# Normalised two-layer block: RWKV mixing, gated layer, rotary attention, top-two expert MLP

A Trainium2 kernel in raw Bass, and a series of changes to it. Each change is traced through the code, then its result is given.

The kernel takes 2048 tokens of 128 channels through four residual sublayers; raw semaphores order the five engines, and most working buffers share one SBUF tensor, `ARENA`. In attention the tensor engine runs `scores` and `weigh` over `VS`, `KS` and `QS`, while the sync engine loads stacks and the scalar engine supplies the exponentials counted by `exp_done`. In the expert layer the gpsimd engine gathers 39 tiles of 128 rows into the `XG` slots and scatters results from the `YG` slots. For each tile the tensor engine turns the rows, the vector engine copies them to `XC`, and gate, up and down matmuls follow in a software pipeline, with SiLU and the final scaling on the scalar engine. Counting semaphores such as `x_turned`, `silu_done`, `tile_scaled` and the per-slot `gathered` and `written` carry each tile from one engine to the next.

## The inputs

The reference program's inputs, by name, type and shape:

~~~text
L0_attn_x: float32 [2, 1024, 128]
L0_attn_w: float32 [128]
L0_attn_u: float32 [128]
L0_attn_rk: float32 [128]
L0_attn_rv: float32 [128]
L0_attn_rr: float32 [128]
L0_attn_crk: float32 [128]
L0_attn_crr: float32 [128]
L0_attn_Wk: float32 [128, 128]
L0_attn_Wv: float32 [128, 128]
L0_attn_Wr: float32 [128, 128]
L0_attn_Wck: float32 [512, 128]
L0_attn_Wcv: float32 [128, 512]
L0_attn_Wcr: float32 [128, 128]
L0_attn_ln1_g: float32 [128]
L0_attn_ln1_b: float32 [128]
L0_attn_ln2_g: float32 [128]
L0_attn_ln2_b: float32 [128]
L0_ffn_wf: float32 [128, 128]
L0_ffn_uf: float32 [128, 128]
L0_ffn_bf: float32 [128]
L0_ffn_wi: float32 [128, 128]
L0_ffn_ui: float32 [128, 128]
L0_ffn_bi: float32 [128]
L0_ffn_wc: float32 [128, 128]
L0_ffn_uc: float32 [128, 128]
L0_ffn_bc: float32 [128]
L0_ffn_wo: float32 [128, 128]
L0_ffn_uo: float32 [128, 128]
L0_ffn_bo: float32 [128]
L0_ffn_in_c: float32 [128]
L1_attn_Wq: float32 [128, 128]
L1_attn_bq: float32 [128]
L1_attn_Wk: float32 [128, 128]
L1_attn_bk: float32 [128]
L1_attn_Wv: float32 [128, 128]
L1_attn_bv: float32 [128]
L1_attn_Wo: float32 [128, 128]
L1_attn_bo: float32 [128]
L1_ffn_w_router: float32 [8, 128]
L1_ffn_w_gate: float32 [8, 352, 128]
L1_ffn_w_up: float32 [8, 352, 128]
L1_ffn_w_down: float32 [8, 128, 352]
~~~

## The kernel

This version passes the check below. Parts that the changes do not touch are left out, as marked.

~~~python
from contextlib import ExitStack
import concourse.bass as bass
from concourse import mybir
ALU = mybir.AluOpType
ACT = mybir.ActivationFunctionType
AXX = mybir.AxisListType.X
F32 = mybir.dt.float32
BF16 = mybir.dt.bfloat16
I32 = mybir.dt.int32
U32 = mybir.dt.uint32
B, T, C = 2, 1024, 128
P = 128
NT = B * T // P
TB = T // P
CH = 512
NCH = B * T // CH
QPB = T // CH
TPC = CH // P
H, D = 16, 8
HG = 4
NG = H // HG
E, FI = 8, 352
FIP = 384
NF = FIP // P
LN_EPS = 1e-5
NEG = -1e38
SCALE = float(D) ** -0.5
BLOCKS = ["wk", "wv", "wr", "wcr", "wck0", "wck1", "wck2", "wck3", "wcv0", "wcv1", "wcv2", "wcv3", "ident",
          "wf", "wi", "wc", "uf", "ui", "uc", "wo", "uo", "aq", "aqr", "ak", "akr", "av", "ao", "row0",
          "ones", "tri", "iota", "slots"]
VECS = ["w", "u", "rk", "rv", "rr", "crk", "crr", "g1", "b1", "g2", "b2", "bf", "bi", "bc", "in_c",
        "bq", "bqr", "bk", "bkr"]
ROWS = ["bo", "bv", "bao"]
Q_PART = (0, 0, 0, 1, 1, 2)
K_PART = (0, 1, 2, 0, 1, 0)
NP6 = len(Q_PART)
STK = D * NP6
NPT = 8
GROUPS = B * NG
UNITS = TB * HG
NPAIR = 2 * B * T
NS = (NPAIR + E * (P - 1)) // P
NSP = 40
NX = 4
MROW = 96
def sandwich_kernel(nc, x_in, wt_in, vec_in, rows_in, cos_in, sin_in, wg_in, wu_in, wd_in, wrt_in, out):
    ctx = ExitStack()
    with ctx:
        def sb(name, shape, dt=F32):
            return ctx.enter_context(nc.sbuf_tensor(name, shape, dt))
        sems = {}
        def S(name):
            if name not in sems:
                sems[name] = ctx.enter_context(nc.semaphore(name))
            return sems[name]
        X = sb("X", [P, NT, C])
        XN = sb("XN", [P, NT, C])
        TM = sb("TM", [P, NT, C])
        CT = sb("CT", [P, B * T])
        XS = sb("XS", [P, B, T + 1])
        WT = sb("WT", [P, len(BLOCKS) * P])
        VEC = sb("VEC", [P, len(VECS)])
        ROW = sb("ROW", [P, len(ROWS) * P])
        OMV = sb("OMV", [P, 8])
        WMA = sb("WMA", [P, 8 * P])
        WMB = sb("WMB", [P, 8 * P])
        COS = sb("COS", [P, T])
        SIN = sb("SIN", [P, T])
        WG = sb("WG", [P, E, FI])
        WU = sb("WU", [P, E, FI])
        WD = sb("WD", [P, E, NF, C])
        WRT = sb("WRT", [P, E])
        ST = sb("ST", [P, NT, 6])
        MV = sb("MV", [P, NT, 2])
        RS = sb("RS", [P, NT])
        RS2 = sb("RS2", [P, NT])
        NV = sb("NV", [P, NT])
        NI = sb("NI", [P, NT], I32)
        ND = sb("ND", [P, NT])
        GB0 = sb("GB0", [P, 4])
        ARENA = sb("ARENA", [P, 96 * 256])
        ps01 = [ctx.enter_context(nc.psum_tensor(f"bank{i}", [P, CH], F32)) for i in range(2)]
        PSP = [ctx.enter_context(nc.psum_tensor(f"banks{2 + 2 * i}", [P, 2 * CH], F32)) for i in range(2)]
        ps67 = [ctx.enter_context(nc.psum_tensor(f"bank{6 + i}", [P, CH], F32)) for i in range(2)]
        PS = [p[:, :] for p in PSP]
        bank = [ps01[0][:, :], ps01[1][:, :], PSP[0][:, 0:CH], PSP[0][:, CH:], PSP[1][:, 0:CH], PSP[1][:, CH:],
                ps67[0][:, :], ps67[1][:, :]]
        def blk(name):
            k = BLOCKS.index(name)
            return WT[:, k * P:(k + 1) * P]
        def vec(name):
            k = VECS.index(name)
            return VEC[:, k:k + 1]
        def row(name):
            k = ROWS.index(name)
            return ROW[:, k * P:(k + 1) * P]
        ident = blk("ident")
        def arena(kib, n, dt=F32):
            v = ARENA[:, kib * 256:kib * 256 + n]
            return v
        Kc = [arena(0 + 4 * b, T) for b in range(B)]
        Vc = [arena(8 + 4 * b, T) for b in range(B)]
        SR = [arena(16 + 4 * b, T) for b in range(B)]
        DD = [arena(24 + 4 * b, T) for b in range(B)]
        EA = [arena(32 + 4 * b, T) for b in range(B)]
        EB = [arena(40 + 4 * b, T) for b in range(B)]
        MM = [arena(48 + 5 * b, T + 1) for b in range(B)]
        SS = [arena(58 + 5 * b, T + 1) for b in range(B)]
        AA = [arena(68 + 5 * b, T + 1) for b in range(B)]
        SG = [arena(78 + 4 * b, T) for b in range(B)]
        RL = [arena(86 + 2 * k, CH) for k in range(4)]
        KC = [arena(2 * k, CH) for k in range(8)]
        SCR = [arena(24 + 2 * k, CH) for k in range(2)]
        OUT1 = arena(32, B * T).rearrange("p (i c) -> p i c", c=C)
        FG = [arena(0 + 2 * k, CH) for k in range(4)]
        IGT = [arena(8 + 2 * k, CH) for k in range(4)]
        GG = [arena(16 + 2 * k, CH) for k in range(4)]
        CST = [arena(24 + 4 * k, T) for k in range(2)]
        HH = arena(40, B * T).rearrange("p (i c) -> p i c", c=C)
        VS = ARENA[:, 0:32 * 256].rearrange("p (i h e) -> p i h e", h=H, e=32)
        PT = [arena(32 + 4 * k, T) for k in range(NPT)]
        RT1 = [arena(48 + 2 * k, CH) for k in range(2)]
        RT2 = [arena(52 + 2 * k, CH) for k in range(2)]
        PARTS = [ARENA[:, (56 + 3 * k) * 256:(59 + 3 * k) * 256].bitcast(BF16).rearrange("p (s t) -> p s t", s=3)
                 for k in range(2)]
        QS = ARENA[:, 64 * 256:80 * 256].bitcast(BF16).rearrange("p (s h t) -> p s h t", s=2, h=HG)
        KS = ARENA[:, 80 * 256:96 * 256].bitcast(BF16).rearrange("p (s h t) -> p s h t", s=2, h=HG)
        OT = XN
        OE = XS[:, :, :].rearrange("p b t -> p (b t)")[:, 0:T]
        IDB = sb("IDB", [P, P], BF16)
        MX = sb("MX", [P, HG * TB, QPB])
        MQ = sb("MQ", [P, HG * TB])
        MR = sb("MR", [P, HG * TB])
        M3 = sb("M3", [P, 3, HG * TB], BF16)
        M3T = sb("M3T", [3 * HG * TB, P], BF16)
        RDEN = sb("RDEN", [P, QPB, TPC, HG])
        QD = nc.dram_tensor("q_stacks", (P, NP6, B * T), BF16, kind="Internal").ap()
        KD = nc.dram_tensor("k_stacks", (P, NP6, B * T), BF16, kind="Internal").ap()
        SL = [arena(0 + 2 * k, FI) for k in range(2)]
        HB = [arena(4 + 2 * k, FIP) for k in range(2)]
        HT = [arena(8 + 2 * k, FIP) for k in range(2)]
        XG = [ARENA[:, (12 * 256 + k * P):(12 * 256 + (k + 1) * P)] for k in range(NX)]
        YG = [ARENA[:, (16 * 256 + k * P):(16 * 256 + (k + 1) * P)] for k in range(NX)]
        XC = [ARENA[:, (14 * 256 + k * P):(14 * 256 + (k + 1) * P)] for k in range(2)]
        LOH = arena(20, 2 * NT * P).rearrange("p (n q) -> p n q", q=P)
        HOH = arena(46, 2 * NT * NSP).rearrange("p (n t) -> p n t", t=NSP)
        HVAL = arena(36, 2 * NT * 2 * NSP).rearrange("p (n t) -> p n t", t=2 * NSP)
        YK = [arena(52 + 8 * k, B * T // 2 * 2).rearrange("p (i c) -> p i c", c=C) for k in range(2)]
        LG = arena(84, NT * E).rearrange("p (i e) -> p i e", e=E)
        TOP = arena(85, NT * 8).rearrange("p (i e) -> p i e", e=8)
        TIX = arena(86, NT * 8).bitcast(U32).rearrange("p (i e) -> p i e", e=8)
        TIF = sb("TIF", [P, 2, NT])
        W12 = sb("W12", [P, 2, NT])
        CHO = arena(72, 2 * NT * E).rearrange("p (k i e) -> p k i e", i=NT, e=E)
        CHS = arena(73, NT * E).rearrange("p (i e) -> p i e", e=E)
        TOT = arena(74, NT * E).rearrange("p (e i) -> p e i", i=NT)
        CUM = arena(75, NT * E).rearrange("p (e i) -> p e i", i=NT)
        BASE = arena(76, NT * E).rearrange("p (i e) -> p i e", e=E)
        PPOS = arena(77, 2 * NT * E).rearrange("p (n e) -> p n e", e=E)
        EXC = arena(78, NSP * E).rearrange("p (t e) -> p t e", e=E)
        NE, TE, TEC, OFF = (ARENA[:, 80 * 256 + k * E:80 * 256 + (k + 1) * E] for k in range(4))
        NEI = ARENA[:, 80 * 256 + 4 * E:80 * 256 + 5 * E].bitcast(I32)
        small = [ARENA[:, 81 * 256 + k * NSP:81 * 256 + (k + 1) * NSP] for k in range(12)]
        POS, LOF, HIF = (v[:, 0:2 * NT] for v in small[0:3])
        POSI, LOI, HII = (v[:, 0:2 * NT].bitcast(I32) for v in small[3:6])
        PAIR, EMPTY, SLOTW = small[6:9]
        EXT = small[9]
        GIX = sb("GIX", [P, NSP], U32)
        SIX = sb("SIX", [P, NSP], U32)
        EXI = sb("EXI", [P, NSP], I32)
        XD = nc.dram_tensor("moe_in", (B * T, C), F32, kind="Internal").ap()
        YD = nc.dram_tensor("moe_out", (NPAIR + NSP * P, C), F32, kind="Internal").ap()
        def side_work(g):
            at = [[] for _ in range(UNITS)]
            if g + 1 < GROUPS:
                todo = [("scores", g + 1, j, qt, kk) for j in range(HG) for qt in range(TB) for kk in range(QPB)]
                last = 26
                for k, op in enumerate(todo):
                    at[k * last // len(todo)].append(op)
                at[29].append(("maxima", g + 1))
            if g >= 1:
                at[9].append(("output", g - 1, 0))
                at[10].append(("output", g - 1, 1))
            return at
        FIRST_SIDE = [("scores", 0, j, qt, kk) for j in range(HG) for qt in range(TB) for kk in range(QPB)]
        FIRST_SIDE += [("maxima", 0)]
        LAST_SIDE = [("output", GROUPS - 1, 0), ("output", GROUPS - 1, 1)]
        every = FIRST_SIDE + [op for g in range(GROUPS) for ops in side_work(g) for op in ops] + LAST_SIDE
        side_at = {op: k for k, op in enumerate(every)}
        block = ctx.enter_context(nc.Block())
        class Steps:
            def __init__(self, eng, name):
                self.eng, self.sem, self.n = eng, S(name), 0
            def __call__(self, ins):
                ins.then_inc(self.sem, 1)
                self.n += 1
            def sync(self):
                self.eng.wait_ge(self.sem, self.n)
        @block.sync
        def _(sp):
            xv = x_in.rearrange("b (i p) c -> b p i c", p=P)
            n0 = BLOCKS.index("wf") * P
            sp.dma_start(X[:, 0:TB, :], xv[0]).then_inc(S("x_loaded0"), 16)
            sp.dma_start(VEC[:, :], vec_in).then_inc(S("vec_loaded"), 16)
            sp.dma_start(WT[:, 0:n0], wt_in[:, 0:n0]).then_inc(S("w1_loaded"), 16)
            sp.dma_start(X[:, TB:NT, :], xv[1]).then_inc(S("x_loaded1"), 16)
            sp.dma_start(WT[:, n0:], wt_in[:, n0:]).then_inc(S("w2_loaded"), 16)
            sp.dma_start(ROW[:, :], rows_in).then_inc(S("w2_loaded"), 16)
            sp.dma_start(COS[:, :], cos_in).then_inc(S("rope_loaded"), 16)
            sp.dma_start(SIN[:, :], sin_in).then_inc(S("rope_loaded"), 16)
            sp.dma_start(WG[:, :, :], wg_in).then_inc(S("moe_loaded"), 16)
            sp.dma_start(WU[:, :, :], wu_in).then_inc(S("moe_loaded"), 16)
            sp.dma_start(WD[:, :, :, :], wd_in).then_inc(S("moe_loaded"), 16)
            sp.dma_start(WRT[:, :], wrt_in).then_inc(S("moe_loaded"), 16)
# ... lines 215 to 227 left out
            def load_stacks(g):
                b, h0, slot = g // NG, g % NG * HG, g % 2
                ts = slice(b * T, (b + 1) * T)
                for dst, src in ((QS, QD), (KS, KD)):
                    v = src.rearrange("(h d) s t -> h (d s) t", d=D)[h0:h0 + HG, :, ts].rearrange("h r t -> r h t")
                    sp.dma_start(dst[0:STK, slot, :, :], v).then_inc(S(f"stacks_loaded{slot}"), 16)
            def place_maxima(g):
                sp.wait_ge(S("side_used"), side_at[("maxima", g)] + 1)
                for k in range(3):
                    dst = QS[MROW + k:MROW + k + 1, g % 2, :, :].rearrange("p h (t q) -> p (h t) q", q=P)
                    sp.dma_start(dst, M3T[k * HG * TB:(k + 1) * HG * TB, :]).then_inc(S("maxima_placed"), 16)
            sp.wait_ge(S("stacks_cleared"), 1)
            for k in range(2):
                sp.wait_ge(S(f"parts_stored{k}"), 48 * NCH)
            load_stacks(0)
            load_stacks(1)
            place_maxima(0)
            for g in range(GROUPS):
                if g + 1 < GROUPS:
                    place_maxima(g + 1)
                if g + 2 < GROUPS:
                    sp.wait_ge(S("scores_filled"), UNITS * (g + 1))
                    load_stacks(g + 2)
            xd = XD.rearrange("(i p) c -> p i c", p=P)
            for b in range(B):
                sp.wait_ge(S(f"m_in_ready{b}"), 1)
                sp.dma_start(xd[:, b * TB:(b + 1) * TB, :], TM[:, b * TB:(b + 1) * TB, :]).then_inc(S("m_stored"), 16)
            for k in range(NX):
                sp.wait_ge(S(f"written{k}"), 16 * len(range(k, NS, NX)))
            yd = YD[0:NPAIR, :].rearrange("(k i p) c -> k p i c", k=2, p=P)
            for b in range(B):
                ts = slice(b * TB, (b + 1) * TB)
                for k in range(2):
                    sp.dma_start(YK[k][:, ts, :], yd[k][:, ts, :]).then_inc(S(f"y_loaded{b}"), 16)
            ov = out.rearrange("b (i p) c -> b p i c", p=P)
            for b in range(B):
                sp.wait_ge(S(f"x_done{b}"), 1)
                sp.dma_start(ov[b], X[:, b * TB:(b + 1) * TB, :]).then_inc(S("out_stored"), 16)
            sp.wait_ge(S("out_stored"), 32)
        @block.gpsimd
        def _(pool):
            st = Steps(pool, "pool_steps")
            st(pool.memset(XS[:, :, 0:1], 0.0))
            for b in range(B):
                st(pool.memset(MM[b][:, 0:1], NEG))
                st(pool.memset(SS[b][:, 0:1], 1.0))
                last = pool.memset(AA[b][:, 0:1], 0.0)
                if b == B - 1:
                    last.then_inc(S("scan_starts_set"), 1)
                else:
                    st(last)
            pool.wait_ge(S("vec_loaded"), 16)
            pool.wait_ge(S("w1_loaded"), 16)
            for k, name in enumerate(("rk", "rv", "rr", "crr", "crk")):
                st(pool.tensor_scalar(OMV[:, k:k + 1], vec(name), -1.0, 1.0, ALU.mult, ALU.add))
            st.sync()
            for k, name in enumerate(("rk", "rv", "rr", "crr")):
                pool.tensor_scalar(WMA[:, k * P:(k + 1) * P], WT[:, k * P:(k + 1) * P], vec(name), None, ALU.mult)
                pool.tensor_scalar(WMB[:, k * P:(k + 1) * P], WT[:, k * P:(k + 1) * P], OMV[:, k:k + 1], None,
                                   ALU.mult).then_inc(S("mix_scaled"), 1)
            pool.tensor_scalar(WMA[:, 4 * P:8 * P], WT[:, 4 * P:8 * P], vec("crk"), None, ALU.mult)
            pool.tensor_scalar(WMB[:, 4 * P:8 * P], WT[:, 4 * P:8 * P], OMV[:, 4:5], None,
                               ALU.mult).then_inc(S("mix_scaled"), 1)
            pool.wait_ge(S("w1_loaded"), 16)
            pool.tensor_copy(IDB[:, :], ident).then_inc(S("ident_bf16"), 1)
            pool.wait_ge(S("kc_ready"), 4 * NCH)
            st(pool.memset(ARENA[:, 64 * 256:96 * 256], 0.0))
            st.sync()
            pool.memset(KS[MROW:MROW + 3, :, :, :], 1.0).then_inc(S("stacks_cleared"), 1)
            pool.wait_ge(S("stacks_cleared"), 1)
            pool.wait_ge(S("h_filled"), NCH)
            st(pool.memset(ARENA[:, 0:32 * 256], 0.0))
            st.sync()
            pool.memset(VS[:, :, :, D:D + 1], 1.0).then_inc(S("v_cleared"), 1)
            pool.wait_ge(S("m_stored"), 32)
            pool.wait_ge(S("slots_ready"), 1)
            for s in range(NS + NX - 1):
                if s < NS:
                    if s >= NX:
                        pool.wait_ge(S("x_turned"), s - NX + 1)
                    pool.indirect_dma_start(XG[s % NX], None, XD, bass.IndirectOffsetOnAxis(GIX[:, s:s + 1], 0))\
                        .then_inc(S(f"gathered{s % NX}"), 16)
                if s >= NX - 1:
                    t = s - NX + 1
                    pool.wait_ge(S("tile_scaled"), t + 1)
                    pool.indirect_dma_start(YD, bass.IndirectOffsetOnAxis(SIX[:, t:t + 1], 0), YG[t % NX], None)\
                        .then_inc(S(f"written{t % NX}"), 16)
        @block.vector
        def _(dve):
            st = Steps(dve, "dve_steps")
            def stats(tiles, src):
                for i in tiles:
                    st(dve.bn_stats(ST[:, i, :], src(i)))
                st.sync()
                for i in tiles:
                    st(dve.bn_aggr(MV[:, i, :], ST[:, i, :]))
                st.sync()
            def rsqrt(dst, var, tiles):
                lo, hi = tiles[0], tiles[-1] + 1
                v, g, d, y = NV[:, lo:hi], NI[:, lo:hi], ND[:, lo:hi], dst[:, lo:hi]
                st(dve.tensor_scalar(v, var, LN_EPS, None, ALU.add))
                st.sync()
                st(dve.tensor_scalar(g, v.bitcast(I32), 1, None, ALU.logical_shift_right))
                st.sync()
                st(dve.tensor_scalar(y.bitcast(I32), g, -1.0, float(0x5F3759DF), ALU.mult, ALU.add))
                st.sync()
                for _ in range(3):
                    st(dve.tensor_tensor(d, y, y, ALU.mult))
                    st.sync()
                    st(dve.scalar_tensor_tensor(out=d, in0=d, scalar=-0.5, in1=v, op0=ALU.mult, op1=ALU.mult))
                    st.sync()
                    st(dve.scalar_tensor_tensor(out=y, in0=d, scalar=1.5, in1=y, op0=ALU.add, op1=ALU.mult))
                    st.sync()
            def var_of(tiles):
                return MV[:, tiles[0]:tiles[-1] + 1, 1]
            def scaled(tiles, dst, src, r, sem=None):
                for i in tiles:
                    ins = dve.tensor_scalar(dst(i), src(i), MV[:, i, 0:1], r[:, i:i + 1], ALU.subtract, ALU.mult)
                    if sem and i == tiles[-1]:
                        ins.then_inc(S(sem), 1)
                    else:
                        st(ins)
            def tm(i):
                return TM[:, i, :]
            def xt(i):
                return X[:, i, :]
            def add_ln(b, src, nxt):
                tiles = range(b * TB, (b + 1) * TB)
                stats(tiles, src)
                rsqrt(RS, var_of(tiles), tiles)
                scaled(tiles, tm, src, RS)
                st.sync()
                ins = dve.tensor_tensor(X[:, tiles[0]:tiles[-1] + 1, :], X[:, tiles[0]:tiles[-1] + 1, :],
                                        TM[:, tiles[0]:tiles[-1] + 1, :], ALU.add)
                if nxt is None:
                    ins.then_inc(S(f"x_done{b}"), 1)
                    return
                st(ins)
                st.sync()
                stats(tiles, xt)
                rsqrt(RS, var_of(tiles), tiles)
                scaled(tiles, tm, xt, RS, nxt)
            for b in range(B):
                tiles = range(b * TB, (b + 1) * TB)
                dve.wait_ge(S(f"x_loaded{b}"), 16)
                stats(tiles, xt)
                rsqrt(RS, var_of(tiles), tiles)
                r1, r2 = RS[:, tiles[0]:tiles[-1] + 1], RS2[:, tiles[0]:tiles[-1] + 1]
                nd = ND[:, tiles[0]:tiles[-1] + 1]
                st(dve.tensor_tensor(nd, r1, r1, ALU.mult))
                st.sync()
                st(dve.tensor_tensor(nd, nd, var_of(tiles), ALU.mult))
                st.sync()
                rsqrt(RS2, nd, tiles)
# ... lines 382 to 433 left out
            def mix_out(c):
                dve.wait_ge(S("cr_sigmoid"), c + 1)
                dve.wait_ge(S("vc_ready"), c + 1)
                o = OUT1[:, c * TPC:(c + 1) * TPC, :]
                dve.tensor_tensor(o, SCR[c % 2].rearrange("p (i c) -> p i c", c=C),
                                  bank[4 + c % 2][:, :].rearrange("p (i c) -> p i c", c=C), ALU.mult)\
                   .then_inc(S("vc_used"), 1)
                dve.wait_ge(S("vc_used"), c + 1)
                st(dve.tensor_tensor(o, o, XN[:, c * TPC:(c + 1) * TPC, :], ALU.add))
# ... lines 443 to 642 left out
            dve.tensor_scalar(GIX[:, :].bitcast(I32), GIX[:, :].bitcast(I32), B * T - 1, None, ALU.bitwise_and)\
               .then_inc(S("slots_ready"), 1)
            for s in range(NS + 1):
                if s < NS:
                    dve.wait_ge(S("x_turned"), s + 1)
                    if s >= 2:
                        dve.wait_ge(S("up_filled"), s - 1)
                    dve.tensor_copy(XC[s % 2], bank[s % 2][:, FIP:]).then_inc(S("xc_ready"), 1)
                if s >= 1:
                    t = s - 1
                    dve.wait_ge(S("silu_done"), t + 1)
                    dve.wait_ge(S("up_filled"), t + 1)
                    if t >= 2:
# ... lines 656 to 665 left out
        def _(act):
# ... lines 667 to 771 left out
            for b in range(B):
                act.wait_ge(S("logit_gap"), b + 1)
                ts = slice(b * TB, (b + 1) * TB)
                act.activation(W12[:, 1, ts], W12[:, 1, ts], ACT.Exp).then_inc(S("gap_exp"), 1)
            for s in range(NS + 2):
                if s < NS:
                    act.wait_ge(S("gate_filled"), s + 1)
                    if s >= 2:
                        act.wait_ge(S("hidden_ready"), s - 1)
                    act.activation(SL[s % 2], bank[s % 2][:, 0:FI], ACT.Silu).then_inc(S("silu_done"), 1)
                if 1 <= s <= NS:
                    t = s - 1
                    act.wait_ge(S("h_turned"), t + 1)
# ... lines 785 to 787 left out
                if s >= 2:
                    t = s - 2
                    act.wait_ge(S("down_done"), t + 1)
                    if t >= NX:
                        act.wait_ge(S(f"written{t % NX}"), 16 * (t // NX))
                    act.activation(YG[t % NX], bank[6 + t % 2][:, 0:P], ACT.Identity,
                                   scale=SLOTW[:, t:t + 1]).then_inc(S("tile_scaled"), 1)
        @block.tensor
        def _(pe):
            def transposes(src, c, dst, sem):
                for j in range(TPC):
                    ins = pe.transpose(dst[:, j * P:(j + 1) * P], src(c * TPC + j), ident)
                ins.then_inc(S(sem), 1)
            def tm(i):
                return TM[:, i, :]
# ... lines 803 to 855 left out
            def kc_out(c):
                pe.wait_ge(S("kc_ready"), 4 * c + 4)
                if c >= 2:
                    pe.wait_ge(S("vc_used"), c - 1)
                for i in range(TPC):
                    for j in range(4):
                        ins = pe.matmul(bank[4 + c % 2][:, i * P:(i + 1) * P], KC[(4 * c + j) % 8][:, i * P:(i + 1) * P],
                                        blk(f"wcv{j}"), start=j == 0, stop=j == 3)
                ins.then_inc(S("vc_ready"), 1)
# ... lines 865 to 905 left out
            def qk_in(c):
                pe.wait_ge(S("a_evacuated"), c + 1)
                for k, name in enumerate(("aq", "aqr", "ak", "akr")):
                    m = 4 * c + k
                    if m >= 8:
                        pe.wait_ge(S("qk_used"), m - 7)
                    pe.matmul(bank[m % 8][:, :], blk(name), CT[:, c * CH:(c + 1) * CH], start=True, stop=True)\
                      .then_inc(S("qk_filled"), 1)
# ... lines 914 to 955 left out
            def scores(u):
                g, kt, j = u // UNITS, u % UNITS // HG, u % HG
                if u % UNITS == 0:
                    pe.wait_ge(S("maxima_placed"), 48 * (g + 1))
                if u >= 2:
                    pe.wait_ge(S("exp_done"), u - 1)
                for q in range(QPB):
                    ins = pe.matmul(PS[u % 2][:, q * CH:(q + 1) * CH], KS[:, g % 2, j, kt * P:(kt + 1) * P],
                                    QS[:, g % 2, j, q * CH:(q + 1) * CH], start=True, stop=True)
                ins.then_inc(S("scores_filled"), 1)
            def weigh(k):
                g, kt = k // TB, k % TB
                pe.wait_ge(S("exp_done"), HG * (k + 1))
                if kt == 0 and g >= 1:
                    pe.wait_ge(S("o_evacuated"), QPB * g)
                for q in range(QPB):
                    for j in range(HG):
                        ins = pe.matmul(bank[6 + q][32 * j:32 * (j + 1), :],
                                        VS[:, g // NG * TB + kt, g % NG * HG + j, :],
                                        PT[(HG * k + j) % NPT][:, q * CH:(q + 1) * CH],
                                        start=kt == 0, stop=kt == TB - 1)
                ins.then_inc(S("av_steps"), 1)
            for op in FIRST_SIDE:
                side(op)
            for g in range(GROUPS):
                work = side_work(g)
                for v in range(UNITS):
                    u = g * UNITS + v
                    scores(u)
                    for op in work[v]:
                        side(op)
                    if u % HG == HG - 1 and u >= HG:
                        weigh(u // HG - 1)
            weigh(GROUPS * TB - 1)
            for op in LAST_SIDE:
                side(op)
            pe.wait_ge(S("side_used"), len(every))
            pe.wait_ge(S("exp_done"), GROUPS * UNITS)
            for c in range(NCH):
                transposes(lambda i: OT[:, i, :], c, bank[c], "o_transposed")
            for c in range(NCH):
                pe.wait_ge(S("ot_evacuated"), c + 1)
                for i in range(TPC):
                    o = bank[4 + c][:, i * P:(i + 1) * P]
                    pe.matmul(o, blk("row0"), row("bao"), start=True, stop=False)
                    ins = pe.matmul(o, CT[:, c * CH + i * P:c * CH + (i + 1) * P], blk("ao"), start=False, stop=True)
                ins.then_inc(S("proj_filled"), 1)
            pe.wait_ge(S("moe_loaded"), 64)
            for b in range(B):
                pe.wait_ge(S(f"m_in_ready{b}"), 1)
                for q in range(QPB):
                    transposes(tm, QPB * b + q, bank[QPB * b + q], "m_transposed")
            for b in range(B):
                pe.wait_ge(S("m_evacuated"), NCH)
                for i in range(b * TB, (b + 1) * TB):
                    ins = pe.matmul(bank[b][:, (i % TB) * E:(i % TB + 1) * E], CT[:, i * P:(i + 1) * P], WRT[:, :],
                                    start=True, stop=True)
                ins.then_inc(S("router_filled"), 1)
            pe.wait_ge(S("choices_ready"), B)
            chosen = CHS.rearrange("p i e -> p (i e)")
            pe.matmul(bank[2][:, 0:NT * E], blk("tri"), chosen, start=True, stop=True)
            pe.matmul(bank[3][:, 0:NT * E], blk("ones"), chosen, start=True, stop=True).then_inc(S("counts_filled"), 1)
            for n in range(2 * NT):
                if n % (NT // 2) == 0:
                    pe.wait_ge(S("onehots_ready"), n // (NT // 2) + 1)
                ins = pe.matmul(bank[4][:, 0:2 * NSP], LOH[:, n, :], HVAL[:, n, :], start=n == 0, stop=n == 2 * NT - 1)
            ins.then_inc(S("table_filled"), 1)
            def turn_x(t):
                pe.wait_ge(S(f"gathered{t % NX}"), 16 * (t // NX + 1))
                if t >= 2:
                    pe.wait_ge(S("silu_done"), t - 1)
                pe.transpose(bank[t % 2][:, FIP:], XG[t % NX], ident).then_inc(S("x_turned"), 1)
            turn_x(0)
            for s in range(NS + 2):
                if s < NS:
                    e = pe.value_load(EXI[0:1, s:s + 1], min_val=0, max_val=E - 1)
                    pe.wait_ge(S("xc_ready"), s + 1)
                    pe.matmul(bank[s % 2][:, 0:FI], XC[s % 2], WG[:, :, :].rearrange("p e f -> p (e f)")[:, bass.ds(e * FI, FI)],
                              start=True, stop=True).then_inc(S("gate_filled"), 1)
                    if s >= 2:
                        pe.wait_ge(S("hidden_ready"), s - 1)
                    pe.matmul(bank[2 + s % 2][:, 0:FI], XC[s % 2], WU[:, :, :].rearrange("p e f -> p (e f)")[:, bass.ds(e * FI, FI)],
                              start=True, stop=True).then_inc(S("up_filled"), 1)
                    if s + 1 < NS:
                        turn_x(s + 1)
                if s >= 2:
                    t = s - 2
                    e = pe.value_load(EXI[0:1, t:t + 1], min_val=0, max_val=E - 1)
                    pe.wait_ge(S("ht_ready"), t + 1)
                    if t >= 2:
                        pe.wait_ge(S("tile_scaled"), t - 1)
                    for j in range(NF):
                        ins = pe.matmul(bank[6 + t % 2][:, 0:P], HT[t % 2][:, j * P:(j + 1) * P],
                                        WD[:, :, :, :].rearrange("p e j c -> p (e j c)")[:, bass.ds(e * (NF * C) + j * C, C)],
                                        start=j == 0, stop=j == NF - 1)
                    ins.then_inc(S("down_done"), 1)
                if 1 <= s <= NS:
                    t = s - 1
                    pe.wait_ge(S("hidden_ready"), t + 1)
                    if t >= 2:
                        pe.wait_ge(S("ht_ready"), t - 1)
                    for j in range(NF):
                        ins = pe.transpose(bank[4 + t % 2][:, j * P:(j + 1) * P], HB[t % 2][:, j * P:(j + 1) * P],
                                           ident)
                    ins.then_inc(S("h_turned"), 1)
_N_OUT = (B, T, C)
def _laid_out(f):
    import numpy as np
    f = {k: np.asarray(v, np.float32) for k, v in f.items()}
    a, l, n = "L0_attn_", "L0_ffn_", "L1_attn_"
    turn = (np.arange(C) // D) * D + (np.arange(C) % D + D // 2) % D
    w = {"wk": f[a + "Wk"].T, "wv": f[a + "Wv"].T, "wr": f[a + "Wr"].T, "wcr": f[a + "Wcr"].T,
         "wf": f[l + "wf"].T, "wi": f[l + "wi"].T, "wc": f[l + "wc"].T, "uf": f[l + "uf"].T, "ui": f[l + "ui"].T,
         "uc": f[l + "uc"].T, "wo": f[l + "wo"].T, "uo": f[l + "uo"].T, "aq": f[n + "Wq"].T, "aqr": f[n + "Wq"][turn].T,
         "ak": f[n + "Wk"].T, "akr": f[n + "Wk"][turn].T, "av": f[n + "Wv"].T, "ao": f[n + "Wo"].T,
         "ident": np.eye(C, dtype=np.float32)}
    for j in range(4):
        w[f"wck{j}"] = f[a + "Wck"].T[:, j * C:(j + 1) * C]
        w[f"wcv{j}"] = f[a + "Wcv"].T[j * C:(j + 1) * C]
    w["row0"] = np.zeros((C, C), np.float32)
    w["row0"][0] = 1.0
    w["ones"] = np.ones((C, C), np.float32)
    w["tri"] = np.triu(np.ones((C, C), np.float32), 1)
    w["iota"] = np.tile(np.arange(C, dtype=np.float32), (C, 1))
    part, pair = np.arange(P)[:, None], np.arange(2 * NT)[None]
    w["slots"] = np.zeros((C, C), np.float32)
    w["slots"][:, 0:NSP] = 1 + NPAIR + np.arange(NSP)[None] * P + part
    w["slots"][:, NSP:NSP + 2 * NT] = 1 + pair * P + part
    v = {"w": f[a + "w"], "u": f[a + "u"], "rk": f[a + "rk"], "rv": f[a + "rv"], "rr": f[a + "rr"],
         "crk": f[a + "crk"], "crr": f[a + "crr"], "g1": f[a + "ln1_g"], "b1": f[a + "ln1_b"], "g2": f[a + "ln2_g"],
         "b2": f[a + "ln2_b"], "bf": f[l + "bf"], "bi": f[l + "bi"], "bc": f[l + "bc"], "in_c": f[l + "in_c"],
         "bq": f[n + "bq"], "bqr": f[n + "bq"][turn], "bk": f[n + "bk"], "bkr": f[n + "bk"][turn]}
    rows = np.zeros((C, len(ROWS) * C), np.float32)
    for k, b in enumerate((f[l + "bo"], f[n + "bv"], f[n + "bo"])):
        rows[0, k * C:(k + 1) * C] = b
    inv = (1.0 / 10000.0 ** (np.arange(0, D, 2, dtype=np.float32) / np.float32(D))).astype(np.float32)
    ang = np.arange(T, dtype=np.float32)[:, None] * inv[None, :]
    ang = np.concatenate([ang, ang], 1).T
    sign = np.where(np.arange(D) < D // 2, -1.0, 1.0).astype(np.float32)[:, None]
    wd = np.zeros((C, E, NF, C), np.float32)
    down = f["L1_ffn_w_down"]
    for j in range(NF):
        part = down[:, :, j * C:(j + 1) * C]
        wd[:part.shape[2], :, j, :] = part.transpose(2, 0, 1)
    return {
        "x": f["L0_attn_x"],
        "wt": np.concatenate([w[k] for k in BLOCKS], 1),
        "vec": np.stack([v[k] for k in VECS], 1),
        "rows": rows,
        "cos": np.tile(np.cos(ang).astype(np.float32), (H, 1)),
        "sin": np.tile((np.sin(ang) * sign).astype(np.float32), (H, 1)),
# ... lines 1107 to 1111 left out
def kernel(**inputs):
# ... lines 1113 to 1117 left out
    for name, a in _laid_out(inputs).items():
        a = np.ascontiguousarray(a)
        arrays[f"in_{name}"] = a
        args.append(nc.dram_tensor(f"in_{name}", a.shape, mybir.dt.from_np(a.dtype), kind="ExternalInput").ap())
    args.append(nc.dram_tensor("out_x", _N_OUT, F32, kind="ExternalOutput").ap())
# ... lines 1123 to 1126 left out
~~~

## The check

Each version is built for the chip and then run in the instruction-level simulator with its race detector on. The run must end, and the outputs must be finite and agree with the reference within bounds. A version can fail by a data race (a PSUM bank conflict among them), a semaphore race, a deadlock, NaN or inf, wrong values, a read of memory that it has not written, or a refusal by the build. The simulator fills memory that was never written with NaN and refuses most reads of bytes that still belong to an earlier tile.

## Change 1, to the kernel above

~~~diff
--- before.py
+++ after.py
@@ -140,8 +140,8 @@
         HB = [arena(4 + 2 * k, FIP) for k in range(2)]
         HT = [arena(8 + 2 * k, FIP) for k in range(2)]
         XG = [ARENA[:, (12 * 256 + k * P):(12 * 256 + (k + 1) * P)] for k in range(NX)]
-        YG = [ARENA[:, (16 * 256 + k * P):(16 * 256 + (k + 1) * P)] for k in range(NX)]
-        XC = [ARENA[:, (14 * 256 + k * P):(14 * 256 + (k + 1) * P)] for k in range(2)]
+        YG = [ARENA[:, (17 * 256 + k * P):(17 * 256 + (k + 1) * P)] for k in range(NX)]
+        XC = [ARENA[:, (16 * 256 + k * P):(16 * 256 + (k + 1) * P)] for k in range(2)]
         LOH = arena(20, 2 * NT * P).rearrange("p (n q) -> p n q", q=P)
         HOH = arena(46, 2 * NT * NSP).rearrange("p (n t) -> p n t", t=NSP)
         HVAL = arena(36, 2 * NT * 2 * NSP).rearrange("p (n t) -> p n t", t=2 * NSP)
~~~

The change moves the two `XC` buffers in `ARENA` from 14 KiB to 16 KiB and the `YG` buffers from 16 KiB to 17 KiB. Two things are to be checked: whether `XC` and `YG` in their new places are disjoint from each other, from `XG` and from `LOH`, and whether every earlier tenant of those bytes, such as `VS`, is finished before they are first written.

`XG` has four slots of 128 words from word 12 * 256 = 3072 and ends before 3584. `XC` now takes words 4096 to 4351, `YG` takes 4352 to 4863, and `LOH` starts at 20 * 256 = 5120. Each range ends before the next begins, so the four share no word.

Words 4096 to 4863 lie inside `VS`, words 0 to 8191. `VS` is read by the matmuls of `weigh`, the last of which is `weigh(GROUPS * TB - 1)`, placed before `turn_x(0)` in the tensor program. The vector engine writes `XC` behind `dve.wait_ge(S("x_turned"), s + 1)`, a count raised by the transpose in `turn_x`. The scalar engine writes `YG` behind `act.wait_ge(S("down_done"), t + 1)`, raised by matmuls later still.

The Trainium skill, page "TensorE: Matmul & The Clock Gate", states that matmuls complete in program order and that a transpose is a matmul. Either count therefore proves that every `weigh` has finished with `VS` before its words are overwritten.

Verdict: it passes the check.

Result: the version passed the check.

## Change 2, on top of change 1

~~~diff
--- before.py
+++ after.py
@@ -41,7 +41,8 @@
 NPAIR = 2 * B * T
 NS = (NPAIR + E * (P - 1)) // P
 NSP = 40
-NX = 4
+NX = 8
+LAG = 6
 MROW = 96
 def sandwich_kernel(nc, x_in, wt_in, vec_in, rows_in, cos_in, sin_in, wg_in, wu_in, wd_in, wrt_in, out):
     ctx = ExitStack()
~~~

The change raises `NX` from 4 to 8, which doubles the `XG` and `YG` slots and their semaphores, and defines `LAG`, which nothing reads yet. Two things are to be checked: whether the last `YG` slots are written only after the matmuls have read any `LOH` bytes they share, and whether the gpsimd loop, scattering `NX - 1` tiles behind its gathers, closes no circle of waits.

`YG` now runs from word 4352 to 5375, and `LOH` starts at 5120, so `YG[6]` lies on `LOH[:, 0, :]` and `YG[7]` on `LOH[:, 1, :]`. The 32 matmuls that read `LOH[:, n, :]` stand before `turn_x(0)`. The scalar engine first writes `YG[6]` behind `down_done` at 7, raised by a matmul issued later. The Trainium skill, page "TensorE: Matmul & The Clock Gate", has matmuls complete in program order, so the `LOH` reads are over. `XG` ends at word 4096, where `XC` begins.

The scatter of tile `t` is in gpsimd trip `t + 7` and waits for `tile_scaled` at `t + 1`. The down matmul of `t` sits in tensor trip `t + 2`, behind `turn_x(t + 3)`, which needs gather `t + 3`; gathers up to `t + 7` are issued. Gather `t + 3` itself stands behind the scatter of `t - 5` and the turning of `t - 5`. Scaling `t` also waits for the scatter of `t - 8`, in trip `t - 1`. Each chain of waits from the scatter of `t` comes back to the scatter of an older tile, so no circle closes.

Verdict: it passes the check.

Result: the version passed the check.

## Change 3, on top of change 2

~~~diff
--- before.py
+++ after.py
@@ -302,14 +302,14 @@
             pool.memset(VS[:, :, :, D:D + 1], 1.0).then_inc(S("v_cleared"), 1)
             pool.wait_ge(S("m_stored"), 32)
             pool.wait_ge(S("slots_ready"), 1)
-            for s in range(NS + NX - 1):
+            for s in range(NS + LAG):
                 if s < NS:
                     if s >= NX:
                         pool.wait_ge(S("x_turned"), s - NX + 1)
                     pool.indirect_dma_start(XG[s % NX], None, XD, bass.IndirectOffsetOnAxis(GIX[:, s:s + 1], 0))\
                         .then_inc(S(f"gathered{s % NX}"), 16)
-                if s >= NX - 1:
-                    t = s - NX + 1
+                if s >= LAG:
+                    t = s - LAG
                     pool.wait_ge(S("tile_scaled"), t + 1)
                     pool.indirect_dma_start(YD, bass.IndirectOffsetOnAxis(SIX[:, t:t + 1], 0), YG[t % NX], None)\
                         .then_inc(S(f"written{t % NX}"), 16)
~~~

The change makes the gpsimd loop issue the scatter of a tile `LAG` steps after its gather, where the distance was `NX - 1`. Two things are to be checked: whether the wait on `tile_scaled` needs only tiles whose gathers were already issued, and whether all `NS` tiles are still scattered once, with the `written` counts that the scalar and sync engines wait for.

In trip `s` the gpsimd engine issues gather `s` first and then waits for `tile_scaled` at `t + 1`, with `t = s - LAG`, so `s` is `t + 6`. The down matmul of tile `t` is in tensor trip `t + 2`, after `turn_x(t + 3)`, which waits for gather `t + 3`. Gathers up to `t + 6`, or all 39, are issued by then. Gather `t + 3` stands behind the scatter of trip `t + 2`, which is tile `t - 4`, and behind the turning of tile `t - 5`. The wait reaches only gathers already issued.

`range(NS + LAG)` gives 45 trips, and `s` from 6 to 44 gives `t` from 0 to 38, each once. Modulo 8, slots 0 to 6 get five scatters and slot 7 gets four, so `written` ends at 80 or 64. That equals `16 * len(range(k, NS, NX))`, which the sync engine waits for. The scalar engine waits for `16 * (t // NX)`, the earlier scatters of that slot; the newest, `t - 8`, is issued in trip `t - 2`, behind the scaling of tile `t - 8` and the turning of older tiles. All counts are reached.

Verdict: it passes the check.

Result: the version passed the check.

## Change 4, to the kernel above

~~~diff
--- before.py
+++ after.py
@@ -1030,6 +1030,8 @@
                 if s < NS:
                     e = pe.value_load(EXI[0:1, s:s + 1], min_val=0, max_val=E - 1)
                     pe.wait_ge(S("xc_ready"), s + 1)
+                    if s >= 2:
+                        pe.wait_ge(S("silu_done"), s - 1)
                     pe.matmul(bank[s % 2][:, 0:FI], XC[s % 2], WG[:, :, :].rearrange("p e f -> p (e f)")[:, bass.ds(e * FI, FI)],
                               start=True, stop=True).then_inc(S("gate_filled"), 1)
                     if s >= 2:
~~~

The change adds, from the third tile on, a tensor-engine wait on `silu_done` before the gate matmul into `bank[s % 2]`. Two things are to be checked: whether the scalar engine can reach count `s - 1` of `silu_done` without anything the tensor engine issues after this wait, and whether that count covers the last read of the bank columns which the matmul overwrites.

The new line asks for `silu_done` at `s - 1`, so for the SiLU of tile `s - 2`. That activation waits for `gate_filled` at `s - 1`, raised in tensor trip `s - 2`. Ahead of it in the scalar program stand, from trip `s - 3`, waits for `h_turned` at `s - 3` and `down_done` at `s - 4`, both raised in tensor trip `s - 3`. Moreover `turn_x(s)`, issued in trip `s - 1`, already contains `pe.wait_ge(S("silu_done"), t - 1)` with `t` equal to `s`. The tensor engine has therefore passed the same count before it meets the new line, which cannot hold it.

The gate matmul overwrites columns 0 to 351 of `bank[s % 2]`. Their last reader is the SiLU of the previous tile of that parity, `s - 2`. The Trainium skill, page "PSUM — Partial Sum Buffer", calls the scalar queue a strict FIFO, so `s - 1` increments stand for tiles 0 to `s - 2`. The count covers that read, and `xc_ready` at `s + 1` covers the vector copy of columns from `FIP` on in the same bank.

Verdict: it passes the check.

Result: the version passed the check.

## Change 5, to the kernel above

~~~diff
--- before.py
+++ after.py
@@ -41,7 +41,8 @@
 NPAIR = 2 * B * T
 NS = (NPAIR + E * (P - 1)) // P
 NSP = 40
-NX = 4
+NX = 8
+LAG = 6
 MROW = 96
 def sandwich_kernel(nc, x_in, wt_in, vec_in, rows_in, cos_in, sin_in, wg_in, wu_in, wd_in, wrt_in, out):
     ctx = ExitStack()
@@ -301,14 +302,14 @@
             pool.memset(VS[:, :, :, D:D + 1], 1.0).then_inc(S("v_cleared"), 1)
             pool.wait_ge(S("m_stored"), 32)
             pool.wait_ge(S("slots_ready"), 1)
-            for s in range(NS + NX - 1):
+            for s in range(NS + LAG):
                 if s < NS:
                     if s >= NX:
                         pool.wait_ge(S("x_turned"), s - NX + 1)
                     pool.indirect_dma_start(XG[s % NX], None, XD, bass.IndirectOffsetOnAxis(GIX[:, s:s + 1], 0))\
                         .then_inc(S(f"gathered{s % NX}"), 16)
-                if s >= NX - 1:
-                    t = s - NX + 1
+                if s >= LAG:
+                    t = s - LAG
                     pool.wait_ge(S("tile_scaled"), t + 1)
                     pool.indirect_dma_start(YD, bass.IndirectOffsetOnAxis(SIX[:, t:t + 1], 0), YG[t % NX], None)\
                         .then_inc(S(f"written{t % NX}"), 16)
~~~

The change raises `NX` to 8, leaves the `ARENA` offsets as they are, and makes the gpsimd loop scatter each tile `LAG`, six, steps after its gather. Two things are to be checked: whether the eight `XG` slots and eight `YG` slots stay clear of `XC`, `LOH` and each other, and whether the scatter's wait on `tile_scaled` needs only tiles already gathered.

Eight `XG` slots take words 3072 to 4095 of `ARENA`. `XC` is still at 14 * 256, words 3584 to 3839, so `XG[4]` is exactly `XC[0]` and `XG[5]` exactly `XC[1]`. `YG` takes 4096 to 5119 and stays clear of `LOH` at 5120.

The gpsimd engine waits for `x_turned` only from `s` = 8 and for `tile_scaled` only from `s` = 6, so after `slots_ready` it issues the first seven gathers with neither wait. The vector engine's first copy, into `XC[0]`, waits for `x_turned` at 1. That comes from `turn_x(0)`, which waited for `gathered0` alone; slot 4's semaphore is first waited for in `turn_x(4)`. The gather into `XG[4]` and this copy write the same 128 words with nothing between them. One order can spoil tile 0 before its gate matmul, the other spoils tile 4 before it is turned. `XG[5]` and `XC[1]` clash likewise, but that copy comes one trip later.

The scatter of `t`, in trip `t + 6`, needs gathers up to `t + 3`, so its wait closes no circle. The two unordered writes remain a data race.

Verdict: it fails with a data race.

Result: the version failed with a data race.

~~~text
RaceCondition: Single-core race (core 0)
WRITE(ARENA) without proper synchronization with prior op WRITE(ARENA) that updates gathered4 to 16, but this WRITE only waited on gathered4 >= 0. The prior op is SDMA packets on SWDGE queue 0 (qPoolDynamic) engines 0,1,2,3,4,5,6,7,8,9,10,11,12,13,14,15 (#4 on engine 0).
Prior Instruction I-228 :  PL DMACopy out=[dt.float32@ARENA_set+3584:[[24576, 128], [1, 128]]] in=[dt.float32@moe_in_set:[[128, 2048], [1, 128]], dt.uint32@GIX_set+4:[[40, 128], [1, 1]], R[Pool_last_index_226]] queue=qPoolDynamic mode=Copy oob_is_err=True cce_op=AluOpType.bypass single_packet=False ant_dge_precooked=False  update:S[gathered4]+=16
[cut]
~~~
